# A change to a kernel

A Trainium2 kernel in Tile. Each change is traced through the code before it is run; then its result is given, and at the end why.

## The reference

~~~python
import numpy as np
import jax
import jax.numpy as jnp
def _softmax(x, axis=-1):
    return jax.nn.softmax(x, axis=axis)
def _gelu(x):
    return jax.nn.gelu(x, approximate=True)
def _silu(x):
    return jax.nn.silu(x)
def _sigmoid(x):
    return jax.nn.sigmoid(x)
def _layernorm(x, axis=-1, eps=1e-05):
    m = jnp.mean(x, axis=axis, keepdims=True)
    v = jnp.var(x, axis=axis, keepdims=True)
    return (x - m) / jnp.sqrt(v + eps)
def _scatter_add(tgt, idx, src, axis=0):
    return tgt.at[idx].add(src)
def _segment_sum(src, seg, n):
    return jax.ops.segment_sum(src, seg, n)
kernel_name = 'mk_flamingo_gated_d1_seqx_r2_f318de'
def setup_inputs(seed: int=0):
    np.random.seed(seed)
    _w = jnp.asarray
    def _rec_inputs():
        import jax
        import jax.numpy as jnp
        _rk = jax.random.key(seed)
        x = -0.000125 + 0.9999 * jax.random.normal(jax.random.fold_in(_rk, 1), (8, 512, 2048), jnp.float32)
        _lenS = 512 - jax.random.randint(jax.random.fold_in(_rk, 7), (8,), 0, max(1, 512 // 4) + 1, jnp.int32)
        _lenS2 = 512 - jax.random.randint(jax.random.fold_in(_rk, 8), (8,), 0, max(1, 512 // 4) + 1, jnp.int32)
        _ctx_4096P = jax.random.normal(jax.random.fold_in(_rk, 11), (8, 16, 2048), jnp.float32)
        _ctx_4096c = jax.random.dirichlet(jax.random.fold_in(_rk, 511), 0.3 * jnp.ones((16,), jnp.float32), (8, 512))
        _ctx_4096t = jnp.einsum('bsk,bkd->bsd', _ctx_4096c, _ctx_4096P)
        _ctx_4096t = _ctx_4096t * jax.lax.rsqrt(jnp.mean(jnp.square(_ctx_4096t)) + 1e-12) * 0.953939
        ctx_4096 = -1.52775e-05 + 0.999936 * (_ctx_4096t + 0.3 * jax.random.normal(jax.random.fold_in(_rk, 611), (8, 512, 2048), jnp.float32))
        _validS = jnp.arange(512)[None, :] < _lenS[:, None]
        _validS2 = jnp.arange(512)[None, :] < _lenS2[:, None]
        _causal = jnp.tril(jnp.ones((512, 512), dtype=bool))
        mask_Bx1x4096_ff1 = jnp.where(jnp.ones((8, 1, 2048), dtype=bool), 1.0, 0.0).astype(jnp.float32)
        _g = jax.random.normal(jax.random.fold_in(_rk, 9001), (2, 1), jnp.float32)
        _g = jnp.sign(_g) * jnp.maximum(jnp.abs(_g), 1.0) + (_g == 0) * 1.0
        g_xattn = _g[0]
        g_ffn = _g[1]
        return (x, ctx_4096, mask_Bx1x4096_ff1, g_xattn, g_ffn)
    x, ctx_4096, mask_Bx1x4096_ff1, g_xattn, g_ffn = _rec_inputs()
    def _L0_xattn_setup():
        import jax, jax.numpy as jnp
        import numpy as np
        W = 128
        H = 8
        D = 512
        DK = D // 2
        def _to_patches(x):
            b, d, s = x.shape
            np_ = s // W
            return x.reshape(b, d, np_, W).transpose(0, 2, 1, 3).reshape(b * np_, d, W)
        key = jax.random.key(seed)
        ks = jax.random.split(key, 10)
        B, S = (8, 2048)
        qk = jax.random.normal(ks[0], (B, D, S), dtype=jnp.float32)
        v = jax.random.normal(ks[1], (B, D, S), dtype=jnp.float32)
        masks = jnp.ones((B, 1, S), dtype=jnp.float32)
        sc = 1.0 / np.sqrt(D)
        Wq = jax.random.normal(ks[2], (DK, D), dtype=jnp.float32) * sc
        bq = jnp.zeros((DK,), dtype=jnp.float32)
        Wk = jax.random.normal(ks[3], (DK, D), dtype=jnp.float32) * sc
        bk = jnp.zeros((DK,), dtype=jnp.float32)
        Wv = jax.random.normal(ks[4], (DK, D), dtype=jnp.float32) * sc
        bv = jnp.zeros((DK,), dtype=jnp.float32)
        Wo = jax.random.normal(ks[5], (D, DK), dtype=jnp.float32) * (1.0 / np.sqrt(DK))
        bo = jnp.zeros((D,), dtype=jnp.float32)
        return dict(qk=qk, v=v, masks=masks, Wq=Wq, bq=bq, Wk=Wk, bk=bk, Wv=Wv, bv=bv, Wo=Wo, bo=bo)
    _L0_xattn_all = _L0_xattn_setup()
    _L0_xattn_in = {k: v for k, v in _L0_xattn_all.items() if k in ('Wq', 'bq', 'Wk', 'bk', 'Wv', 'bv', 'Wo', 'bo')}
    del _L0_xattn_all
    def _L0_ffn_setup():
        import jax, jax.numpy as jnp
        import numpy as np
        K_TOP = 8
        key = jax.random.key(seed)
        k1, k2, k3 = jax.random.split(key, 3)
        B, S, H, E = (4, 2048, 2048, 64)
        hidden_states = jax.random.normal(k1, (B, S, H), dtype=jnp.float32)
        router_weight = jax.random.normal(k2, (E, H), dtype=jnp.float32)
        router_bias = jnp.zeros((E,), dtype=jnp.float32)
        expert_bias = jax.random.normal(k3, (E, H), dtype=jnp.float32) * 0.1
        return {'hidden_states': hidden_states, 'router_weight': router_weight, 'router_bias': router_bias, 'expert_bias': expert_bias}
    _L0_ffn_all = _L0_ffn_setup()
    _L0_ffn_in = {k: v for k, v in _L0_ffn_all.items() if k in ('router_weight', 'router_bias', 'expert_bias')}
    del _L0_ffn_all
    return {'x': x, 'ctx_4096': ctx_4096, 'mask_Bx1x4096_ff1': mask_Bx1x4096_ff1, 'g_xattn': g_xattn, 'g_ffn': g_ffn, 'L0_xattn_Wq': _L0_xattn_in['Wq'], 'L0_xattn_bq': _L0_xattn_in['bq'], 'L0_xattn_Wk': _L0_xattn_in['Wk'], 'L0_xattn_bk': _L0_xattn_in['bk'], 'L0_xattn_Wv': _L0_xattn_in['Wv'], 'L0_xattn_bv': _L0_xattn_in['bv'], 'L0_xattn_Wo': _L0_xattn_in['Wo'], 'L0_xattn_bo': _L0_xattn_in['bo'], 'L0_ffn_router_weight': _L0_ffn_in['router_weight'], 'L0_ffn_router_bias': _L0_ffn_in['router_bias'], 'L0_ffn_expert_bias': _L0_ffn_in['expert_bias']}
def reference(x, ctx_4096, mask_Bx1x4096_ff1, g_xattn, g_ffn, L0_xattn_Wq, L0_xattn_bq, L0_xattn_Wk, L0_xattn_bk, L0_xattn_Wv, L0_xattn_bv, L0_xattn_Wo, L0_xattn_bo, L0_ffn_router_weight, L0_ffn_router_bias, L0_ffn_expert_bias):
    import jax
    import jax.numpy as jnp
    def _L0_xattn_ref(qk, v, masks, Wq, bq, Wk, bk, Wv, bv, Wo, bo):
        import jax, jax.numpy as jnp
        import numpy as np
        W = 128
        H = 8
        D = 512
        DK = D // 2
        def _to_patches(x):
            b, d, s = x.shape
            np_ = s // W
            return x.reshape(b, d, np_, W).transpose(0, 2, 1, 3).reshape(b * np_, d, W)
        B, _, S = qk.shape
        np_ = S // W
        qp = _to_patches(qk)
        vp = _to_patches(v)
        mp = _to_patches(masks)
        q = jnp.einsum('ed,bdw->bew', Wq, qp) + bq[:, None]
        k = jnp.einsum('ed,bdw->bew', Wk, qp) + bk[:, None]
        val = jnp.einsum('ed,bdw->bew', Wv, vp) + bv[:, None]
        BN = q.shape[0]
        dh = DK // H
        qh = q.reshape(BN, H, dh, W)
        kh = k.reshape(BN, H, dh, W)
        vh = val.reshape(BN, H, dh, W)
        scores = jnp.einsum('bhdi,bhdj->bhij', qh, kh) / jnp.sqrt(jnp.asarray(dh, qh.dtype))
        scores = jnp.where(mp[:, :, None, :] > 0, scores, jnp.asarray(-1000000000.0, scores.dtype))
        attn = jax.nn.softmax(scores, axis=-1)
        o = jnp.einsum('bhij,bhdj->bhdi', attn, vh).reshape(BN, DK, W)
        o = jax.nn.gelu(o, approximate=False)
        out = jnp.einsum('de,bew->bdw', Wo, o) + bo[:, None]
        out = out.reshape(B, np_, D, W).transpose(0, 2, 1, 3).reshape(B, D, S)
        out = out * masks
        return out
    def _L0_ffn_ref(hidden_states, router_weight, router_bias, expert_bias):
        import jax, jax.numpy as jnp
        import numpy as np
        K_TOP = 8
        B, S, H = hidden_states.shape
        E = router_weight.shape[0]
        T = B * S
        flat = hidden_states.reshape(T, H)
        logits = jnp.einsum('th,eh->te', flat, router_weight) + router_bias
        scores = jax.nn.softmax(logits, axis=-1)
        topk_w, topk_idx = jax.lax.top_k(scores, K_TOP)
        w_sum = topk_w.sum(axis=-1, keepdims=True)
        w_dense = jnp.zeros((T, E), dtype=scores.dtype).at[jnp.arange(T)[:, None], topk_idx].add(topk_w)
        bias_mix = jnp.einsum('te,eh->th', w_dense, expert_bias)
        out = flat * w_sum + bias_mix
        return out.reshape(B, S, H)
    x = x + jnp.tanh(g_xattn[0]) * _L0_xattn_ref(_layernorm(x, axis=-1), ctx_4096, mask_Bx1x4096_ff1, L0_xattn_Wq, L0_xattn_bq, L0_xattn_Wk, L0_xattn_bk, L0_xattn_Wv, L0_xattn_bv, L0_xattn_Wo, L0_xattn_bo)
    x = x + jnp.tanh(g_ffn[0]) * _L0_ffn_ref(_layernorm(x, axis=-1), L0_ffn_router_weight, L0_ffn_router_bias, L0_ffn_expert_bias)
    return x
~~~

## The kernel

This version passes the check below.

~~~python
import math
from contextlib import ExitStack
import concourse.bass as bass
import concourse.tile as tile
from concourse import mybir
from concourse.masks import make_identity
from concourse._compat import with_exitstack
F32 = mybir.dt.float32
BF16 = mybir.dt.bfloat16
AF = mybir.ActivationFunctionType
ALU = mybir.AluOpType
AX = mybir.AxisListType
PSUM = bass.MemoryType.PSUM
P = 128
EPS = 1e-5
NEG = -1e9
def bf16_terms(value, n):
    import ml_dtypes
    terms = []
    for _ in range(n):
        t = float(ml_dtypes.bfloat16(value))
        terms.append(t)
        value -= t
    assert value == 0.0
    return terms
@with_exitstack
def flamingo_gated_kernel(
    ctx: ExitStack,
    tc: tile.TileContext,
    x: bass.AP,
    c: bass.AP,
    masks: bass.AP,
    g_xattn: bass.AP,
    g_ffn: bass.AP,
    wqT: bass.AP,
    bq: bass.AP,
    wkT: bass.AP,
    bk: bass.AP,
    wvT: bass.AP,
    bv: bass.AP,
    woT: bass.AP,
    bo: bass.AP,
    rwT: bass.AP,
    rb: bass.AP,
    eb: bass.AP,
    out: bass.AP,
):
    nc = tc.nc
    B, D, S = x.shape
    DK = wqT.shape[1]
    E = eb.shape[0]
    H = 8
    DH = DK // H
    W = P
    NM = D // P
    NE = DK // P
    HR = P // DH
    CW = 512
    NCH = S // CW
    NPC = CW // W
    NHALF = 2
    PH = NPC // NHALF
    HW = PH * W
    NST = S // 512
    NK = S // P
    scale = 1.0 / math.sqrt(DH)
    const = ctx.enter_context(tc.tile_pool(name="const", bufs=1))
    xpool = ctx.enter_context(tc.tile_pool(name="xpool", bufs=6))
    p2 = ctx.enter_context(tc.tile_pool(name="p2", bufs=2))
    small = ctx.enter_context(tc.tile_pool(name="small", bufs=3))
    ps_sc = ctx.enter_context(tc.tile_pool(name="ps_sc", bufs=2, space=PSUM))
    ps_tr = ctx.enter_context(tc.tile_pool(name="ps_tr", bufs=2, space=PSUM))
    ps_mm = ctx.enter_context(tc.tile_pool(name="ps_mm", bufs=3, space=PSUM))
    ps_av = ctx.enter_context(tc.tile_pool(name="ps_av", bufs=1, space=PSUM))
    def load_x(b):
        tiles = []
        for m in range(NM):
            xt = xpool.tile([P, S], F32, tag="x", name=f"x_{b}_{m}")
            nc.sync.dma_start(xt, x[b, m * P : (m + 1) * P, :])
            tiles.append(xt)
        return tiles
    xs_next = load_x(0)
    wq_sb = const.tile([P, NM, DK], F32, name="wq_sb")
    wk_sb = const.tile([P, NM, DK], F32, name="wk_sb")
    wv_sb = const.tile([P, NM, DK], F32, name="wv_sb")
    for t, src in ((wq_sb, wqT), (wk_sb, wkT), (wv_sb, wvT)):
        nc.scalar.dma_start(t, src.rearrange("(m p) e -> p m e", p=P))
    wo_sb = const.tile([P, NE, D], F32, name="wo_sb")
    nc.scalar.dma_start(wo_sb, woT.rearrange("(t p) d -> p t d", p=P))
    rw_sb = const.tile([P, NK, E], F32, name="rw_sb")
    nc.scalar.dma_start(rw_sb, rwT.rearrange("(k p) e -> p k e", p=P))
    eb_sb = const.tile([E, S], F32, name="eb_sb")
    nc.scalar.dma_start(eb_sb, eb)
    bq_sb = const.tile([P, NE], F32, name="bq_sb")
    bk_sb = const.tile([P, NE], F32, name="bk_sb")
    bo_sb = const.tile([P, NM], F32, name="bo_sb")
    with nc.allow_non_contiguous_dma(reason="short bias vectors onto partitions"):
        nc.scalar.dma_start(bq_sb, bq.rearrange("(t p) -> p t", p=P))
        nc.scalar.dma_start(bk_sb, bk.rearrange("(t p) -> p t", p=P))
        nc.scalar.dma_start(bo_sb, bo.rearrange("(t p) -> p t", p=P))
    bv_sb = const.tile([P, DK], F32, name="bv_sb")
    nc.scalar.dma_start(bv_sb, bv.partition_broadcast(P))
    rb_sb = const.tile([P, E], F32, name="rb_sb")
    nc.scalar.dma_start(rb_sb, rb.partition_broadcast(P))
    gates = const.tile([P, 2], F32, name="gates")
    nc.scalar.dma_start(gates[:, 0:1], g_xattn.partition_broadcast(P))
    nc.scalar.dma_start(gates[:, 1:2], g_ffn.partition_broadcast(P))
    tgates = const.tile([P, 2], F32, name="tgates")
    nc.scalar.activation(tgates, gates, AF.Tanh)
    bqs_sb = const.tile([P, NE], F32, name="bqs_sb")
    nc.vector.tensor_scalar_mul(bqs_sb, bq_sb, scale)
    ident = const.tile([P, P], F32, name="ident")
    make_identity(nc, ident)
    eps_sb = const.tile([P, 1], F32, name="eps_sb")
    nc.vector.memset(eps_sb, EPS)
    negw = const.tile([P, P], BF16, name="negw")
    nc.vector.memset(negw, 0.0)
    for i, t in enumerate(bf16_terms(NEG, 3)):
        nc.vector.memset(negw[32 * i : 32 * i + 1, :], t)
    kblk = []
    for hf in range(NHALF):
        kb = const.tile([P, NE, PH, HR, W], F32, name=f"kblk{hf}")
        nc.gpsimd.memset(kb, 0.0)
        kblk.append(kb)
    def rstd_of(mv, name):
        r = small.tile([P, NM], F32, tag="rstd", name=name)
        nc.scalar.activation(r, mv[:, :, 1], AF.Sqrt, bias=eps_sb)
        nc.vector.reciprocal(r, r)
        return r
    for b in range(B):
        xs = xs_next
        mv1 = small.tile([P, NM, 2], F32, tag="mv1", name=f"mv1_{b}")
        for m in range(NM):
            st = small.tile([P, NST, 6], F32, tag="st1", name=f"st1_{b}_{m}")
            for i in range(NST):
                nc.vector.bn_stats(st[:, i, :], xs[m][:, i * 512 : (i + 1) * 512])
            nc.vector.bn_aggr(mv1[:, m, :], st)
        rs1 = rstd_of(mv1, f"rs1_{b}")
        st2 = [
            small.tile([P, NCH, 6], F32, tag=f"st2_{m}", name=f"st2_{b}_{m}", bufs=2)
            for m in range(NM)
        ]
        for ch in range(NCH):
            cs = slice(ch * CW, (ch + 1) * CW)
            n = f"{b}_{ch}"
            cx = p2.tile([P, NM, CW], F32, tag="cx", name=f"cx_{n}")
            nc.sync.dma_start(cx, c[b, :, cs].rearrange("(m p) s -> p m s", p=P))
            mk = p2.tile([P, CW], F32, tag="mk", name=f"mk_{n}")
            nc.sync.dma_start(mk, masks[b, :, cs].to_broadcast([P, CW]))
            m01 = p2.tile([P, CW], F32, tag="m01", name=f"m01_{n}")
            nc.vector.tensor_scalar(m01, mk, 0.0, None, ALU.is_gt)
            mneg = p2.tile([P, CW], BF16, tag="mneg", name=f"mneg_{n}")
            nc.vector.tensor_scalar(mneg, m01, -1.0, 1.0, ALU.mult, ALU.add)
            xn = p2.tile([P, NM, CW], F32, tag="xn", name=f"xn_{n}")
            for m in range(NM):
                nc.vector.tensor_scalar(
                    xn[:, m, :], xs[m][:, cs], mv1[:, m, 0:1], rs1[:, m : m + 1],
                    ALU.subtract, ALU.mult,
                )
            qs = p2.tile([P, NE, CW], F32, tag="qs", name=f"qs_{n}")
            for t in range(NE):
                ts = slice(t * P, (t + 1) * P)
                pq = ps_mm.tile([P, CW], F32, tag="mm", name=f"pq_{n}_{t}")
                for m in range(NM):
                    nc.tensor.matmul(
                        pq, wq_sb[:, m, ts], xn[:, m, :], start=(m == 0), stop=(m == NM - 1)
                    )
                nc.scalar.activation(
                    qs[:, t, :], pq, AF.Identity, bias=bqs_sb[:, t : t + 1], scale=scale
                )
                pk = ps_mm.tile([P, CW], F32, tag="mm", name=f"pk_{n}_{t}")
                for m in range(NM):
                    nc.tensor.matmul(
                        pk, wk_sb[:, m, ts], xn[:, m, :], start=(m == 0), stop=(m == NM - 1)
                    )
                for hf in range(NHALF):
                    hs = slice(hf * HW, (hf + 1) * HW)
                    for r in range(HR):
                        rows = slice(r * DH, (r + 1) * DH)
                        nc.vector.scalar_tensor_tensor(
                            kblk[hf][rows, t, :, r, :],
                            pk[rows, hs].rearrange("p (a w) -> p a w", w=W),
                            bk_sb[rows, t : t + 1],
                            m01[rows, hs].rearrange("p (a w) -> p a w", w=W),
                            ALU.add,
                            ALU.mult,
                        )
            vT = p2.tile([P, NPC, DK], F32, tag="vT", name=f"vT_{n}")
            for hp in range(NPC // 2):
                pv = ps_mm.tile([P, 2, DK], F32, tag="mm", name=f"pv_{n}_{hp}")
                for i in range(2):
                    a = 2 * hp + i
                    for m in range(NM):
                        nc.tensor.matmul(
                            pv[:, i, :], cx[:, m, a * W : (a + 1) * W], wv_sb[:, m, :],
                            start=(m == 0), stop=(m == NM - 1),
                        )
                nc.vector.tensor_tensor(
                    vT[:, 2 * hp : 2 * hp + 2, :], pv,
                    bv_sb[:, None, :].to_broadcast([P, 2, DK]), ALU.add,
                )
            o = p2.tile([P, NE, CW], F32, tag="o", name=f"o_{n}")
            for a in range(NPC):
                hf, ah = a // PH, a % PH
                ws = slice(a * W, (a + 1) * W)
                at = p2.tile([P, H, W], F32, tag="at", name=f"at_{n}_{a}")
                nmx = small.tile([P, H], F32, tag="nmx", name=f"nmx_{n}_{a}")
                rsum = small.tile([P, H], F32, tag="rsum", name=f"rsum_{n}_{a}")
                for t in range(NE):
                    sc = ps_sc.tile([P, HR, W], F32, tag="sc", name=f"sc_{n}_{a}_{t}")
                    nc.tensor.matmul(
                        sc, negw, mneg[:, None, ws].to_broadcast([P, HR, W]),
                        start=True, stop=False,
                    )
                    nc.tensor.matmul(
                        sc, qs[:, t, ws], kblk[hf][:, t, ah, :, :], start=False, stop=True
                    )
                    nc.vector.tensor_reduce(
                        nmx[:, t * HR : (t + 1) * HR], sc, AX.X, ALU.max, negate=True
                    )
                    for r in range(HR):
                        h = t * HR + r
                        nc.scalar.activation(
                            at[:, h, :], sc[:, r, :], AF.Exp,
                            bias=nmx[:, h : h + 1], accum_out=rsum[:, h : h + 1],
                        )
                nc.vector.reciprocal(rsum, rsum)
                nc.gpsimd.tensor_tensor(
                    at, at, rsum[:, :, None].to_broadcast([P, H, W]), ALU.mult
                )
                atT = p2.tile([P, H, W], F32, tag="atT", name=f"atT_{n}_{a}")
                for t in range(NE):
                    pt = ps_tr.tile([P, HR, W], F32, tag="tr", name=f"pt_{n}_{a}_{t}")
                    for r in range(HR):
                        nc.tensor.transpose(pt[:, r, :], at[:, t * HR + r, :], ident)
                    nc.scalar.copy(atT[:, t * HR : (t + 1) * HR, :], pt)
                pa = ps_av.tile([P, NE, W], F32, tag="av", name=f"pa_{n}_{a}")
                for t in range(NE):
                    for r in range(HR):
                        h = t * HR + r
                        nc.tensor.matmul(
                            pa[r * DH : (r + 1) * DH, t, :],
                            vT[:, a, h * DH : (h + 1) * DH],
                            atT[:, h, :],
                            start=True,
                            stop=True,
                        )
                nc.vector.tensor_copy(o[:, :, ws], pa)
            nc.scalar.activation(o, o, AF.Gelu)
            for m in range(NM):
                po = ps_mm.tile([P, CW], F32, tag="mm", name=f"po_{n}_{m}")
                for t in range(NE):
                    nc.tensor.matmul(
                        po, wo_sb[:, t, m * P : (m + 1) * P], o[:, t, :],
                        start=(t == 0), stop=(t == NE - 1),
                    )
                tmp = p2.tile([P, CW], F32, tag="tmp", name=f"tmp_{n}_{m}")
                nc.vector.scalar_tensor_tensor(
                    tmp, po, bo_sb[:, m : m + 1], mk, ALU.add, ALU.mult
                )
                nc.vector.scalar_tensor_tensor(
                    xs[m][:, cs], tmp, tgates[:, 0:1], xs[m][:, cs], ALU.mult, ALU.add
                )
                nc.vector.bn_stats(st2[m][:, ch, :], xs[m][:, cs])
        if b + 1 < B:
            xs_next = load_x(b + 1)
        mv2 = small.tile([P, NM, 2], F32, tag="mv2", name=f"mv2_{b}")
        for m in range(NM):
            nc.vector.bn_aggr(mv2[:, m, :], st2[m])
        rs2 = rstd_of(mv2, f"rs2_{b}")
        for m in range(NM):
            n = f"{b}_{m}"
            x2 = p2.tile([P, S], F32, tag="x2", name=f"x2_{n}")
            nc.vector.tensor_scalar(
                x2, xs[m], mv2[:, m, 0:1], rs2[:, m : m + 1], ALU.subtract, ALU.mult
            )
            pl = ps_mm.tile([P, E], F32, tag="mm", name=f"pl_{n}")
            for k4 in range(NK // 4):
                px = ps_tr.tile([P, 4, P], F32, tag="tr", name=f"px_{n}_{k4}")
                for i in range(4):
                    k = 4 * k4 + i
                    nc.tensor.transpose(px[:, i, :], x2[:, k * P : (k + 1) * P], ident)
                x2T = p2.tile([P, 4, P], F32, tag="x2T", name=f"x2T_{n}_{k4}", bufs=3)
                nc.scalar.copy(x2T, px)
                for i in range(4):
                    k = 4 * k4 + i
                    nc.tensor.matmul(
                        pl, x2T[:, i, :], rw_sb[:, k, :], start=(k == 0), stop=(k == NK - 1)
                    )
            lg = small.tile([P, E], F32, tag="lg", name=f"lg_{n}")
            nc.vector.tensor_tensor(lg, pl, rb_sb, ALU.add)
            nm = small.tile([P, 1], F32, tag="nm", name=f"nm_{n}")
            nc.vector.tensor_reduce(nm, lg, AX.X, ALU.max, negate=True)
            es = small.tile([P, 1], F32, tag="es", name=f"es_{n}")
            nc.scalar.activation(lg, lg, AF.Exp, bias=nm, accum_out=es)
            nc.vector.reciprocal(es, es)
            nc.vector.tensor_scalar_mul(lg, lg, es)
            top = small.tile([P, 8], F32, tag="top", name=f"top_{n}")
            nc.vector.max(top, lg)
            rest = small.tile([P, E], F32, tag="rest", name=f"rest_{n}")
            nc.vector.match_replace(rest, top, lg, 0.0)
            nc.vector.tensor_tensor(rest, lg, rest, ALU.subtract)
            wsum = small.tile([P, 1], F32, tag="wsum", name=f"wsum_{n}")
            nc.vector.tensor_reduce(wsum, top, AX.X, ALU.add)
            pw = ps_tr.tile([E, P], F32, tag="tr", name=f"pw_{n}")
            nc.tensor.transpose(pw, rest, ident)
            wT = small.tile([E, P], F32, tag="wT", name=f"wT_{n}")
            nc.scalar.copy(wT, pw)
            for j in range(S // 512):
                js = slice(j * 512, (j + 1) * 512)
                pb = ps_mm.tile([P, 512], F32, tag="mm", name=f"pb_{n}_{j}")
                nc.tensor.matmul(pb, wT, eb_sb[:, js], start=True, stop=True)
                nc.vector.scalar_tensor_tensor(
                    x2[:, js], x2[:, js], wsum, pb, ALU.mult, ALU.add
                )
            nc.vector.scalar_tensor_tensor(
                xs[m], x2, tgates[:, 1:2], xs[m], ALU.mult, ALU.add
            )
            nc.sync.dma_start(out[b, m * P : (m + 1) * P, :], xs[m])
_TRANSPOSED = ["L0_xattn_Wq", "L0_xattn_Wk", "L0_xattn_Wv", "L0_xattn_Wo", "L0_ffn_router_weight"]
_INS = [
    "x", "ctx_4096", "mask_Bx1x4096_ff1", "g_xattn", "g_ffn",
    "L0_xattn_Wq", "L0_xattn_bq", "L0_xattn_Wk", "L0_xattn_bk", "L0_xattn_Wv", "L0_xattn_bv",
    "L0_xattn_Wo", "L0_xattn_bo",
    "L0_ffn_router_weight", "L0_ffn_router_bias", "L0_ffn_expert_bias",
]
_OUT = ((8, 512, 2048), "float32")
def kernel(**inputs):
    import numpy as np
    import concourse.bacc as bacc
    from concourse.bass_utils import run_bass_kernel_spmd
    nc = bacc.Bacc("TRN2", target_bir_lowering=False, num_devices=1)
    arrays, args = {}, []
    for name in _INS:
        a = np.asarray(inputs[name])
        a = np.ascontiguousarray(a.T if name in _TRANSPOSED else a)
        arrays[f"in_{name}"] = a
        args.append(
            nc.dram_tensor(f"in_{name}", a.shape, mybir.dt.from_np(a.dtype), kind="ExternalInput").ap()
        )
    shape, dtype = _OUT
    res = nc.dram_tensor(
        "out_dram", shape, mybir.dt.from_np(np.dtype(dtype)), kind="ExternalOutput"
    ).ap()
    with tile.TileContext(nc) as tc:
        flamingo_gated_kernel(tc, *args, res)
    r = run_bass_kernel_spmd(nc, [arrays], core_ids=[0])
    return r.results[0]["out_dram"]
~~~

## The check

Each version is built for the chip and then run in the instruction-level simulator with its race detector on. The run must end, and the outputs must be finite and agree with the reference within bounds. A version can fail by a data race, a semaphore race, a deadlock, NaN or inf, wrong values, a read of memory that it has not written, or a refusal by the build. The simulator fills memory that was never written with NaN and refuses most reads of bytes that still belong to an earlier tile. Tile gives a tile its slot at its first write; tiles of one tag take their slots in the order in which the code first writes them, while other ready work may be reordered; a deadlock over slots is found when the kernel is built.

## Change 1, to the kernel above

~~~diff
--- before.py
+++ after.py
@@ -65,21 +65,20 @@
     NK = S // P
     scale = 1.0 / math.sqrt(DH)
     const = ctx.enter_context(tc.tile_pool(name="const", bufs=1))
-    xpool = ctx.enter_context(tc.tile_pool(name="xpool", bufs=6))
+    xpool = ctx.enter_context(tc.tile_pool(name="xpool", bufs=8))
     p2 = ctx.enter_context(tc.tile_pool(name="p2", bufs=2))
     small = ctx.enter_context(tc.tile_pool(name="small", bufs=3))
     ps_sc = ctx.enter_context(tc.tile_pool(name="ps_sc", bufs=2, space=PSUM))
     ps_tr = ctx.enter_context(tc.tile_pool(name="ps_tr", bufs=2, space=PSUM))
     ps_mm = ctx.enter_context(tc.tile_pool(name="ps_mm", bufs=3, space=PSUM))
     ps_av = ctx.enter_context(tc.tile_pool(name="ps_av", bufs=1, space=PSUM))
-    def load_x(b):
-        tiles = []
-        for m in range(NM):
-            xt = xpool.tile([P, S], F32, tag="x", name=f"x_{b}_{m}")
-            nc.sync.dma_start(xt, x[b, m * P : (m + 1) * P, :])
-            tiles.append(xt)
-        return tiles
-    xs_next = load_x(0)
+    xs = {}
+    def load_x(b, m):
+        xt = xpool.tile([P, S], F32, tag="x", name=f"x_{b}_{m}")
+        nc.sync.dma_start(xt, x[b, m * P : (m + 1) * P, :])
+        xs[b, m] = xt
+    for m in range(NM):
+        load_x(0, m)
     wq_sb = const.tile([P, NM, DK], F32, name="wq_sb")
     wk_sb = const.tile([P, NM, DK], F32, name="wk_sb")
     wv_sb = const.tile([P, NM, DK], F32, name="wv_sb")
@@ -111,8 +110,6 @@
     nc.vector.tensor_scalar_mul(bqs_sb, bq_sb, scale)
     ident = const.tile([P, P], F32, name="ident")
     make_identity(nc, ident)
-    eps_sb = const.tile([P, 1], F32, name="eps_sb")
-    nc.vector.memset(eps_sb, EPS)
     negw = const.tile([P, P], BF16, name="negw")
     nc.vector.memset(negw, 0.0)
     for i, t in enumerate(bf16_terms(NEG, 3)):
@@ -123,172 +120,202 @@
         nc.gpsimd.memset(kb, 0.0)
         kblk.append(kb)
     def rstd_of(mv, name):
+        v = small.tile([P, NM], F32, tag="var", name=f"v{name}")
+        nc.vector.tensor_scalar(v, mv[:, :, 1], EPS, None, ALU.add)
         r = small.tile([P, NM], F32, tag="rstd", name=name)
-        nc.scalar.activation(r, mv[:, :, 1], AF.Sqrt, bias=eps_sb)
+        nc.scalar.activation(r, v, AF.Sqrt)
         nc.vector.reciprocal(r, r)
+        y = small.tile([P, NM], F32, tag="newton", name=f"y{name}")
+        nc.vector.tensor_tensor(y, r, r, ALU.mult)
+        nc.vector.tensor_tensor(y, y, v, ALU.mult)
+        nc.vector.tensor_scalar(y, y, -0.5, 1.5, ALU.mult, ALU.add)
+        nc.vector.tensor_tensor(r, r, y, ALU.mult)
         return r
-    for b in range(B):
-        xs = xs_next
-        mv1 = small.tile([P, NM, 2], F32, tag="mv1", name=f"mv1_{b}")
+    ln1, ln2 = {}, {}
+    def stats_x(b):
+        mv = small.tile([P, NM, 2], F32, tag="mv1", name=f"mv1_{b}")
         for m in range(NM):
             st = small.tile([P, NST, 6], F32, tag="st1", name=f"st1_{b}_{m}")
             for i in range(NST):
-                nc.vector.bn_stats(st[:, i, :], xs[m][:, i * 512 : (i + 1) * 512])
-            nc.vector.bn_aggr(mv1[:, m, :], st)
-        rs1 = rstd_of(mv1, f"rs1_{b}")
-        st2 = [
+                nc.vector.bn_stats(st[:, i, :], xs[b, m][:, i * 512 : (i + 1) * 512])
+            nc.vector.bn_aggr(mv[:, m, :], st)
+        ln1[b] = mv, rstd_of(mv, f"rs1_{b}")
+        ln2[b] = [
             small.tile([P, NCH, 6], F32, tag=f"st2_{m}", name=f"st2_{b}_{m}", bufs=2)
             for m in range(NM)
         ]
-        for ch in range(NCH):
-            cs = slice(ch * CW, (ch + 1) * CW)
-            n = f"{b}_{ch}"
-            cx = p2.tile([P, NM, CW], F32, tag="cx", name=f"cx_{n}")
-            nc.sync.dma_start(cx, c[b, :, cs].rearrange("(m p) s -> p m s", p=P))
-            mk = p2.tile([P, CW], F32, tag="mk", name=f"mk_{n}")
-            nc.sync.dma_start(mk, masks[b, :, cs].to_broadcast([P, CW]))
-            m01 = p2.tile([P, CW], F32, tag="m01", name=f"m01_{n}")
-            nc.vector.tensor_scalar(m01, mk, 0.0, None, ALU.is_gt)
+    loaded, made = {}, {}
+    def load_chunk(b, ch):
+        cs = slice(ch * CW, (ch + 1) * CW)
+        cx = p2.tile([P, NM, CW], F32, tag="cx", name=f"cx_{b}_{ch}")
+        nc.sync.dma_start(cx, c[b, :, cs].rearrange("(m p) s -> p m s", p=P))
+        mk = p2.tile([P, CW], F32, tag="mk", name=f"mk_{b}_{ch}")
+        nc.sync.dma_start(mk, masks[b, :, cs].to_broadcast([P, CW]))
+        loaded[b, ch] = cx, mk
+    def project_steps(b, ch):
+        cs = slice(ch * CW, (ch + 1) * CW)
+        n = f"{b}_{ch}"
+        cx, mk = loaded.pop((b, ch))
+        t = {}
+        def norm():
+            t["m01"] = p2.tile([P, CW], F32, tag="m01", name=f"m01_{n}")
+            nc.vector.tensor_scalar(t["m01"], mk, 0.0, None, ALU.is_gt)
             mneg = p2.tile([P, CW], BF16, tag="mneg", name=f"mneg_{n}")
-            nc.vector.tensor_scalar(mneg, m01, -1.0, 1.0, ALU.mult, ALU.add)
-            xn = p2.tile([P, NM, CW], F32, tag="xn", name=f"xn_{n}")
+            nc.vector.tensor_scalar(mneg, t["m01"], -1.0, 1.0, ALU.mult, ALU.add)
+            mv, rs = ln1[b]
+            t["xn"] = p2.tile([P, NM, CW], F32, tag="xn", name=f"xn_{n}", bufs=1)
             for m in range(NM):
                 nc.vector.tensor_scalar(
-                    xn[:, m, :], xs[m][:, cs], mv1[:, m, 0:1], rs1[:, m : m + 1],
+                    t["xn"][:, m, :], xs[b, m][:, cs], mv[:, m, 0:1], rs[:, m : m + 1],
                     ALU.subtract, ALU.mult,
                 )
+            vT = p2.tile([P, NPC, DK], F32, tag="vT", name=f"vT_{n}")
             qs = p2.tile([P, NE, CW], F32, tag="qs", name=f"qs_{n}")
-            for t in range(NE):
-                ts = slice(t * P, (t + 1) * P)
-                pq = ps_mm.tile([P, CW], F32, tag="mm", name=f"pq_{n}_{t}")
+            o = p2.tile([P, NE, CW], F32, tag="o", name=f"o_{n}")
+            t["vT"], t["qs"] = vT, qs
+            made[b, ch] = mk, mneg, qs, vT, o
+        def values(hp):
+            pv = ps_mm.tile([P, 2, DK], F32, tag="mm", name=f"pv_{n}_{hp}")
+            for i in range(2):
+                a = 2 * hp + i
                 for m in range(NM):
                     nc.tensor.matmul(
-                        pq, wq_sb[:, m, ts], xn[:, m, :], start=(m == 0), stop=(m == NM - 1)
+                        pv[:, i, :], cx[:, m, a * W : (a + 1) * W], wv_sb[:, m, :],
+                        start=(m == 0), stop=(m == NM - 1),
                     )
-                nc.scalar.activation(
-                    qs[:, t, :], pq, AF.Identity, bias=bqs_sb[:, t : t + 1], scale=scale
-                )
-                pk = ps_mm.tile([P, CW], F32, tag="mm", name=f"pk_{n}_{t}")
+            nc.vector.tensor_tensor(
+                t["vT"][:, 2 * hp : 2 * hp + 2, :], pv,
+                bv_sb[:, None, :].to_broadcast([P, 2, DK]), ALU.add,
+            )
+        def queries(e):
+            pq = ps_mm.tile([P, CW], F32, tag="mm", name=f"pq_{n}_{e}")
+            for m in range(NM):
+                nc.tensor.matmul(
+                    pq, wq_sb[:, m, e * P : (e + 1) * P], t["xn"][:, m, :],
+                    start=(m == 0), stop=(m == NM - 1),
+                )
+            nc.scalar.activation(
+                t["qs"][:, e, :], pq, AF.Identity, bias=bqs_sb[:, e : e + 1], scale=scale
+            )
+        def keys(hf):
+            hs = slice(hf * HW, (hf + 1) * HW)
+            pk = ps_mm.tile([P, NE, PH, W], F32, tag="mm", name=f"pk_{n}_{hf}")
+            for e in range(NE):
                 for m in range(NM):
                     nc.tensor.matmul(
-                        pk, wk_sb[:, m, ts], xn[:, m, :], start=(m == 0), stop=(m == NM - 1)
+                        pk[:, e, :, :], wk_sb[:, m, e * P : (e + 1) * P], t["xn"][:, m, hs],
+                        start=(m == 0), stop=(m == NM - 1),
                     )
-                for hf in range(NHALF):
-                    hs = slice(hf * HW, (hf + 1) * HW)
-                    for r in range(HR):
-                        rows = slice(r * DH, (r + 1) * DH)
-                        nc.vector.scalar_tensor_tensor(
-                            kblk[hf][rows, t, :, r, :],
-                            pk[rows, hs].rearrange("p (a w) -> p a w", w=W),
-                            bk_sb[rows, t : t + 1],
-                            m01[rows, hs].rearrange("p (a w) -> p a w", w=W),
-                            ALU.add,
-                            ALU.mult,
-                        )
-            vT = p2.tile([P, NPC, DK], F32, tag="vT", name=f"vT_{n}")
-            for hp in range(NPC // 2):
-                pv = ps_mm.tile([P, 2, DK], F32, tag="mm", name=f"pv_{n}_{hp}")
-                for i in range(2):
-                    a = 2 * hp + i
-                    for m in range(NM):
-                        nc.tensor.matmul(
-                            pv[:, i, :], cx[:, m, a * W : (a + 1) * W], wv_sb[:, m, :],
-                            start=(m == 0), stop=(m == NM - 1),
-                        )
-                nc.vector.tensor_tensor(
-                    vT[:, 2 * hp : 2 * hp + 2, :], pv,
-                    bv_sb[:, None, :].to_broadcast([P, 2, DK]), ALU.add,
-                )
-            o = p2.tile([P, NE, CW], F32, tag="o", name=f"o_{n}")
-            for a in range(NPC):
-                hf, ah = a // PH, a % PH
-                ws = slice(a * W, (a + 1) * W)
-                at = p2.tile([P, H, W], F32, tag="at", name=f"at_{n}_{a}")
-                nmx = small.tile([P, H], F32, tag="nmx", name=f"nmx_{n}_{a}")
-                rsum = small.tile([P, H], F32, tag="rsum", name=f"rsum_{n}_{a}")
-                for t in range(NE):
-                    sc = ps_sc.tile([P, HR, W], F32, tag="sc", name=f"sc_{n}_{a}_{t}")
-                    nc.tensor.matmul(
-                        sc, negw, mneg[:, None, ws].to_broadcast([P, HR, W]),
-                        start=True, stop=False,
+            for e in range(NE):
+                for r in range(HR):
+                    rows = slice(r * DH, (r + 1) * DH)
+                    nc.vector.scalar_tensor_tensor(
+                        kblk[hf][rows, e, :, r, :],
+                        pk[rows, e, :, :],
+                        bk_sb[rows, e : e + 1],
+                        t["m01"][rows, hs].rearrange("p (a w) -> p a w", w=W),
+                        ALU.add,
+                        ALU.mult,
                     )
-                    nc.tensor.matmul(
-                        sc, qs[:, t, ws], kblk[hf][:, t, ah, :, :], start=False, stop=True
-                    )
-                    nc.vector.tensor_reduce(
-                        nmx[:, t * HR : (t + 1) * HR], sc, AX.X, ALU.max, negate=True
-                    )
-                    for r in range(HR):
-                        h = t * HR + r
-                        nc.scalar.activation(
-                            at[:, h, :], sc[:, r, :], AF.Exp,
-                            bias=nmx[:, h : h + 1], accum_out=rsum[:, h : h + 1],
-                        )
-                nc.vector.reciprocal(rsum, rsum)
-                nc.gpsimd.tensor_tensor(
-                    at, at, rsum[:, :, None].to_broadcast([P, H, W]), ALU.mult
-                )
-                atT = p2.tile([P, H, W], F32, tag="atT", name=f"atT_{n}_{a}")
-                for t in range(NE):
-                    pt = ps_tr.tile([P, HR, W], F32, tag="tr", name=f"pt_{n}_{a}_{t}")
-                    for r in range(HR):
-                        nc.tensor.transpose(pt[:, r, :], at[:, t * HR + r, :], ident)
-                    nc.scalar.copy(atT[:, t * HR : (t + 1) * HR, :], pt)
-                pa = ps_av.tile([P, NE, W], F32, tag="av", name=f"pa_{n}_{a}")
-                for t in range(NE):
-                    for r in range(HR):
-                        h = t * HR + r
-                        nc.tensor.matmul(
-                            pa[r * DH : (r + 1) * DH, t, :],
-                            vT[:, a, h * DH : (h + 1) * DH],
-                            atT[:, h, :],
-                            start=True,
-                            stop=True,
-                        )
-                nc.vector.tensor_copy(o[:, :, ws], pa)
-            nc.scalar.activation(o, o, AF.Gelu)
+        return [
+            lambda: (norm(), values(0), queries(0)),
+            lambda: (values(1), queries(1)),
+            lambda: keys(0),
+            lambda: keys(1),
+        ]
+    def softmax(b, ch, a):
+        _, mneg, qs, _, _ = made[b, ch]
+        n = f"{b}_{ch}_{a}"
+        ws = slice(a * W, (a + 1) * W)
+        at = p2.tile([P, H, W], F32, tag="at", name=f"at_{n}")
+        nmx = small.tile([P, H], F32, tag="nmx", name=f"nmx_{n}")
+        rsum = small.tile([P, H], F32, tag="rsum", name=f"rsum_{n}")
+        for e in range(NE):
+            sc = ps_sc.tile([P, HR, W], F32, tag="sc", name=f"sc_{n}_{e}")
+            nc.tensor.matmul(
+                sc, negw, mneg[:, None, ws].to_broadcast([P, HR, W]), start=True, stop=False
+            )
+            nc.tensor.matmul(
+                sc, qs[:, e, ws], kblk[a // PH][:, e, a % PH, :, :], start=False, stop=True
+            )
+            nc.vector.tensor_reduce(
+                nmx[:, e * HR : (e + 1) * HR], sc, AX.X, ALU.max, negate=True
+            )
+            for r in range(HR):
+                h = e * HR + r
+                nc.scalar.activation(
+                    at[:, h, :], sc[:, r, :], AF.Exp,
+                    bias=nmx[:, h : h + 1], accum_out=rsum[:, h : h + 1],
+                )
+        nc.vector.reciprocal(rsum, rsum)
+        nc.gpsimd.tensor_tensor(at, at, rsum[:, :, None].to_broadcast([P, H, W]), ALU.mult)
+        return at
+    def weigh(b, ch, a, at):
+        _, _, _, vT, o = made[b, ch]
+        n = f"{b}_{ch}_{a}"
+        atT = p2.tile([P, H, W], F32, tag="atT", name=f"atT_{n}")
+        for e in range(NE):
+            pt = ps_tr.tile([P, HR, W], F32, tag="tr", name=f"pt_{n}_{e}")
+            for r in range(HR):
+                nc.tensor.transpose(pt[:, r, :], at[:, e * HR + r, :], ident)
+            nc.scalar.copy(atT[:, e * HR : (e + 1) * HR, :], pt)
+        pa = ps_av.tile([P, NE, W], F32, tag="av", name=f"pa_{n}")
+        for h in range(H):
+            e, r = h // HR, h % HR
+            nc.tensor.matmul(
+                pa[r * DH : (r + 1) * DH, e, :], vT[:, a, h * DH : (h + 1) * DH], atT[:, h, :],
+                start=True, stop=True,
+            )
+        nc.vector.tensor_copy(o[:, :, a * W : (a + 1) * W], pa)
+    def attended(b, ch):
+        cs = slice(ch * CW, (ch + 1) * CW)
+        n = f"{b}_{ch}"
+        mk, _, _, _, o = made.pop((b, ch))
+        nc.scalar.activation(o, o, AF.Gelu)
+        for m in range(NM):
+            po = ps_mm.tile([P, CW], F32, tag="mm", name=f"po_{n}_{m}")
+            for e in range(NE):
+                nc.tensor.matmul(
+                    po, wo_sb[:, e, m * P : (m + 1) * P], o[:, e, :],
+                    start=(e == 0), stop=(e == NE - 1),
+                )
+            tmp = p2.tile([P, CW], F32, tag="tmp", name=f"tmp_{n}_{m}")
+            nc.vector.scalar_tensor_tensor(tmp, po, bo_sb[:, m : m + 1], mk, ALU.add, ALU.mult)
+            xc = xs[b, m][:, cs]
+            nc.vector.scalar_tensor_tensor(xc, tmp, tgates[:, 0:1], xc, ALU.mult, ALU.add)
+            nc.vector.bn_stats(ln2[b][m][:, ch, :], xc)
+    def expert_steps(b):
+        t = {}
+        NG = 4
+        def start():
+            mv = small.tile([P, NM, 2], F32, tag="mv2", name=f"mv2_{b}")
             for m in range(NM):
-                po = ps_mm.tile([P, CW], F32, tag="mm", name=f"po_{n}_{m}")
-                for t in range(NE):
-                    nc.tensor.matmul(
-                        po, wo_sb[:, t, m * P : (m + 1) * P], o[:, t, :],
-                        start=(t == 0), stop=(t == NE - 1),
-                    )
-                tmp = p2.tile([P, CW], F32, tag="tmp", name=f"tmp_{n}_{m}")
-                nc.vector.scalar_tensor_tensor(
-                    tmp, po, bo_sb[:, m : m + 1], mk, ALU.add, ALU.mult
-                )
-                nc.vector.scalar_tensor_tensor(
-                    xs[m][:, cs], tmp, tgates[:, 0:1], xs[m][:, cs], ALU.mult, ALU.add
-                )
-                nc.vector.bn_stats(st2[m][:, ch, :], xs[m][:, cs])
-        if b + 1 < B:
-            xs_next = load_x(b + 1)
-        mv2 = small.tile([P, NM, 2], F32, tag="mv2", name=f"mv2_{b}")
-        for m in range(NM):
-            nc.vector.bn_aggr(mv2[:, m, :], st2[m])
-        rs2 = rstd_of(mv2, f"rs2_{b}")
-        for m in range(NM):
+                nc.vector.bn_aggr(mv[:, m, :], ln2[b][m])
+            t["ln"] = mv, rstd_of(mv, f"rs2_{b}")
+        def route(m, g):
             n = f"{b}_{m}"
-            x2 = p2.tile([P, S], F32, tag="x2", name=f"x2_{n}")
-            nc.vector.tensor_scalar(
-                x2, xs[m], mv2[:, m, 0:1], rs2[:, m : m + 1], ALU.subtract, ALU.mult
-            )
-            pl = ps_mm.tile([P, E], F32, tag="mm", name=f"pl_{n}")
-            for k4 in range(NK // 4):
-                px = ps_tr.tile([P, 4, P], F32, tag="tr", name=f"px_{n}_{k4}")
-                for i in range(4):
-                    k = 4 * k4 + i
-                    nc.tensor.transpose(px[:, i, :], x2[:, k * P : (k + 1) * P], ident)
-                x2T = p2.tile([P, 4, P], F32, tag="x2T", name=f"x2T_{n}_{k4}", bufs=3)
-                nc.scalar.copy(x2T, px)
-                for i in range(4):
-                    k = 4 * k4 + i
-                    nc.tensor.matmul(
-                        pl, x2T[:, i, :], rw_sb[:, k, :], start=(k == 0), stop=(k == NK - 1)
-                    )
-            lg = small.tile([P, E], F32, tag="lg", name=f"lg_{n}")
-            nc.vector.tensor_tensor(lg, pl, rb_sb, ALU.add)
+            if g == 0:
+                mv, rs = t["ln"]
+                t["x2"] = p2.tile([P, S], F32, tag="x2", name=f"x2_{n}", bufs=1)
+                nc.vector.tensor_scalar(
+                    t["x2"], xs[b, m], mv[:, m, 0:1], rs[:, m : m + 1], ALU.subtract, ALU.mult
+                )
+                t["lg"] = small.tile([P, E], F32, tag="lg", name=f"lg_{n}")
+            px = ps_tr.tile([P, NG, P], F32, tag="tr", name=f"px_{n}_{g}")
+            for i in range(NG):
+                k = NG * g + i
+                nc.tensor.transpose(px[:, i, :], t["x2"][:, k * P : (k + 1) * P], ident)
+            x2T = p2.tile([P, NG, P], F32, tag="x2T", name=f"x2T_{n}_{g}")
+            nc.scalar.copy(x2T, px)
+            pl = ps_mm.tile([P, E], F32, tag="mm", name=f"pl_{n}_{g}")
+            for i in range(NG):
+                nc.tensor.matmul(
+                    pl, x2T[:, i, :], rw_sb[:, NG * g + i, :], start=(i == 0), stop=(i == NG - 1)
+                )
+            nc.vector.tensor_tensor(t["lg"], pl, rb_sb if g == 0 else t["lg"], ALU.add)
+        def mix(m):
+            n = f"{b}_{m}"
+            lg, x2 = t["lg"], t["x2"]
             nm = small.tile([P, 1], F32, tag="nm", name=f"nm_{n}")
             nc.vector.tensor_reduce(nm, lg, AX.X, ALU.max, negate=True)
             es = small.tile([P, 1], F32, tag="es", name=f"es_{n}")
@@ -313,10 +340,52 @@
                 nc.vector.scalar_tensor_tensor(
                     x2[:, js], x2[:, js], wsum, pb, ALU.mult, ALU.add
                 )
-            nc.vector.scalar_tensor_tensor(
-                xs[m], x2, tgates[:, 1:2], xs[m], ALU.mult, ALU.add
-            )
-            nc.sync.dma_start(out[b, m * P : (m + 1) * P, :], xs[m])
+            xt = xs.pop((b, m))
+            nc.vector.scalar_tensor_tensor(xt, x2, tgates[:, 1:2], xt, ALU.mult, ALU.add)
+            nc.sync.dma_start(out[b, m * P : (m + 1) * P, :], xt)
+            if b + 2 < B:
+                load_x(b + 2, m)
+        steps = [start]
+        for m in range(NM):
+            steps += [lambda m=m, g=g: route(m, g) for g in range(NK // NG)]
+            steps.append(lambda m=m: mix(m))
+        return steps
+    chunks = [(b, ch) for b in range(B) for ch in range(NCH)]
+    load_chunk(*chunks[0])
+    load_chunk(*chunks[1])
+    stats_x(0)
+    for m in range(NM):
+        load_x(1, m)
+    for step in project_steps(*chunks[0]):
+        step()
+    before, experts = None, []
+    def finish(patch):
+        weigh(*patch)
+        b, ch, a, _ = patch
+        if a == NPC - 1:
+            attended(b, ch)
+            if ch == NCH - 1:
+                experts.extend(expert_steps(b))
+    for i, (b, ch) in enumerate(chunks):
+        if i + 2 < len(chunks):
+            load_chunk(*chunks[i + 2])
+        steps = []
+        for a in range(NPC):
+            at = softmax(b, ch, a)
+            if a == 0 and i + 1 < len(chunks):
+                steps = project_steps(*chunks[i + 1])
+                if chunks[i + 1][1] == 0:
+                    stats_x(chunks[i + 1][0])
+            if steps:
+                steps.pop(0)()
+            for _ in range(min(2, len(experts))):
+                experts.pop(0)()
+            if before is not None:
+                finish(before)
+            before = (b, ch, a, at)
+    finish(before)
+    for step in experts:
+        step()
 _TRANSPOSED = ["L0_xattn_Wq", "L0_xattn_Wk", "L0_xattn_Wv", "L0_xattn_Wo", "L0_ffn_router_weight"]
 _INS = [
     "x", "ctx_4096", "mask_Bx1x4096_ff1", "g_xattn", "g_ffn",
~~~

### Trace

1. The hunks in order:
   - `xpool` goes from 6 to 8 slots; `load_x(b, m)` fills a dict `xs[b, m]`.
   - `eps_sb` goes; `rstd_of` adds EPS on VectorE, takes Sqrt, and applies a Newton step (tags `var`, `newton`).
   - The batch body is split into `stats_x`, `load_chunk`, `project_steps` (`norm`, `values`, `queries`, `keys`), `softmax`, `weigh`, `attended` and `expert_steps`. `xn` and `x2` get `bufs=1`, and `x2T` drops from 3 to 2.
   - `pk` is now one tile per half, `[P, NE, PH, W]`. `pl` is one tile per group, summed into `lg` in SBUF.
   - A driver interleaves chunk i's softmax, chunk i+1's projection, the expert steps, and the previous patch's `weigh`.

2. Space, per partition.
   - const: wq, wk, wv 12288; wo 4096; rw 4096; eb 8192; bv 1024; rb 256; ident 512; negw 256; kblk 16384; six short tiles at 32 B, 192. Sum 47296.
   - xpool: 8 x 8192 = 65536.
   - p2: cx 16384, mk 4096, m01 4096, mneg 2048, xn 8192, qs 8192, vT 8192, o 8192, at 8192, atT 8192, tmp 4096, x2 8192, x2T 4096. Sum 92160.
   - small: three slots of 1472 B (mv1, mv2, st1, var, rstd, newton, nmx, rsum, lg, rest, top, nm, es, wsum, wT) are 4416, plus st2 at 4 x 2 x 96 = 768. Sum 5184.
   - The total is 210176 B. The Trainium skill's SBUF page gives about 208 KiB usable, 212992 B. The old version needs 16384 less for x, 18432 more in p2, 192 less in small and 32 more for `eps_sb`, which is 212064. The new one is smaller, so it fits. PSUM stays 2+2+3+1 = 8 banks.

3. Does `keys` overwrite `kblk` while chunk i still needs it? In iteration i, `steps.pop(0)()` runs after `softmax(b, ch, a)`. Step 2, `keys(0)`, runs at a=2; `kblk[0]` is read through `kblk[a // PH]` only at a=0 and 1. `keys(1)` runs at a=3, after softmax a=3, the last reader of `kblk[1]`. All four steps are traced before iteration i+1. Tile orders the write after read. Off-diagonal zeros stay, since only `[rows, e, :, r, :]` is written.

4. `pk` layout: 2 x 2 x 128 fp32 = 2 KiB, one bank. `pk[:, e, :, :]` receives 256 columns of `xn[:, m, hs]`, so element (a, w) is patch 2*hf+a, matching `kblk[..., a % PH, ...]`. The e=1 `start` clears the bank's bits, but e=0's four matmuls are complete by then and its data stays; the Trainium skill's PSUM page says bits, not data, are cleared. The output view is 3-D against a 2-D moving operand. Both name 256 contiguous elements per partition, within one bank. Whether the builder compares ranks is not shown; the counts and hardware patterns are legal.

5. `mk` with 2 slots is the tight place. `load_chunk(chunks[i+2])` is emitted at the top of iteration i, but `mk_{i-1}` is last read in `attended(i-1)`, emitted at the end of a=0 of iteration i. So `mk_{i+1}` cannot land before `attended(i-1)`, while `norm(i+1)`, which reads it, is traced before `attended(i-1)`. Is that a cycle? `attended(i-1)` needs `po` slots in tag `mm`, after `pv_{i+1,0}` and `pq_{i+1,0}` in write order.
   - `pq` needs `xn_{i+1}`, made from `xs`, `mv`, `rs`, without `mk`; `qs_{i+1}` takes `qs_{i-1}`'s slot, whose last reader is softmax (i-1, 3), already traced.
   - `pv` needs `cx_{i+1}` and drains to `vT_{i+1}`, whose slot is freed by `weigh(i-1, 3)`. That needs `tr`, `av`, `at` and `atT`, and no `mm` tile.
   - In the projection of chunk i+1, only `m01`, `mneg` and later `keys` wait for `mk_{i+1}`, and nothing `attended(i-1)` needs follows those.

   The graph has no cycle; VectorE's stream only needs `m01` reordered behind ready work, which the scheduler may do. On the sync queue, `cx_{i+1}` precedes `mk_{i+1}` in trace order, and `attended(i-1)` needs no later load.

6. Can expert steps close a cycle with `pv` held? At a=0 of chunk 1 of batch b+1 the pops are routes 6 and 7; at chunk 2 they are step 14 (route) and step 15 (`mix(2)`). `px` tiles free once copied to `x2T`, and `x2T` frees by `pl`. With `pv` holding one `mm` slot, two remain for `pq`, `pl`, `pb`, each drained by VectorE or ScalarE with no tie to `weigh`. Then `pt` gets its `tr` slot, `weigh` runs and `pv` drains. No cycle.

7. Are x tiles there in time? `expert_steps` gives 1 + 4 x 5 = 21 steps, appended at a=0 of (b+1, 0) after that trip's pops. Pops: 6 in chunk 0, 8 in chunk 1, 7 of 8 possible in chunk 2. All end before (b+1, 3), a=0, where `stats_x(b+2)` reads `xs[b+2, m]`. Each `load_x(b + 2, m)` follows the `out` store of `x_{b,m}`, so it takes that slot out of 8. `stats_x` runs before the first projection step, so `ln1` is set. For b=6, 7 no load is made. The last batch's steps run in the final loop.

8. In-place updates of x: `norm(b, ch)` reads columns ch before `attended(b, ch)` writes them, and `stats_x(b)` reads the whole tile in (b-1, 3), before `attended(b, 0)`. `start` runs after `attended(b, 3)`, so `ln2[b]` is full.

9. Other slots. `at` k reuses k-2's slot, whose `weigh` is already traced. `xn` (`bufs=1`) is rewritten at a=0 after `keys(1)` of the previous iteration. `x2` (`bufs=1`) is rewritten after `mix(m)`. `rstd`, 3 slots: rs1_0, rs1_1, rs2_0, then rs1_2 at (1, 3) replaces rs1_0, last read by norm (0, 3) in iteration (0, 2). rs2_1 at (2, 0) replaces rs1_1, last read in (1, 2). `st2`, 2 slots, spans two batches. `mneg_{i+1}` replaces `mneg_{i-1}`, finished with softmax (i-1, 3).

10. Arithmetic: y = 1.5 - 0.5 r²v and r·y is the Newton step for 1/sqrt(v), with v including EPS. For `lg`, g=0 writes pl + rb and later groups add pl to `lg`, covering k = 0..15 through `NG * g + i`. Every byte is written before its first read. `m=m, g=g` bind the loop values; `mix` reads `t["lg"]` and `t["x2"]` before the next `route(m, 0)` replaces them.

11. No fault was found. The riskiest access is `norm(i+1)` reading `mk_{i+1}` from a slot freed only by the later-traced `attended(i-1)`. It closes because `t["xn"]` and `pv` depend only on `xs`, `ln1` and `cx`. The remaining doubts are that slot order and the rank of `pk[:, e, :, :]`. The forecast is a pass.

Verdict before the run: it passes the check (chance of passing: 85 in 100).

### Result

The version passed the check.

## Why change 1 passed

A near version gave wrong values:

~~~text
output 0 (8, 512, 2048): relative error 1.058e-01 (under 2e-2 is asked for); farthest at (5, 137, 332): 0.2448137104511261 for -0.14560766518115997
~~~

From that version to this one:

~~~diff
--- before.py
+++ after.py
@@ -188,26 +188,29 @@
                 bv_sb[:, None, :].to_broadcast([P, 2, DK]), ALU.add,
             )
-        def project(w, e, name):
-            pp = ps_mm.tile([P, CW], F32, tag="mm", name=f"{name}_{n}_{e}")
+        def queries(e):
+            pq = ps_mm.tile([P, CW], F32, tag="mm", name=f"pq_{n}_{e}")
             for m in range(NM):
                 nc.tensor.matmul(
-                    pp, w[:, m, e * P : (e + 1) * P], t["xn"][:, m, :],
+                    pq, wq_sb[:, m, e * P : (e + 1) * P], t["xn"][:, m, :],
                     start=(m == 0), stop=(m == NM - 1),
                 )
-            return pp
-        def queries(e):
             nc.scalar.activation(
-                t["qs"][:, e, :], project(wq_sb, e, "pq"), AF.Identity,
-                bias=bqs_sb[:, e : e + 1], scale=scale,
-            )
-        def keys(e):
-            pk = project(wk_sb, e, "pk")
-            for hf in range(NHALF):
-                hs = slice(hf * HW, (hf + 1) * HW)
+                t["qs"][:, e, :], pq, AF.Identity, bias=bqs_sb[:, e : e + 1], scale=scale
+            )
+        def keys(hf):
+            hs = slice(hf * HW, (hf + 1) * HW)
+            pk = ps_mm.tile([P, NE, PH, W], F32, tag="mm", name=f"pk_{n}_{hf}")
+            for e in range(NE):
+                for m in range(NM):
+                    nc.tensor.matmul(
+                        pk[:, e, :, :], wk_sb[:, m, e * P : (e + 1) * P], t["xn"][:, m, hs],
+                        start=(m == 0), stop=(m == NM - 1),
+                    )
+            for e in range(NE):
                 for r in range(HR):
                     rows = slice(r * DH, (r + 1) * DH)
                     nc.vector.scalar_tensor_tensor(
                         kblk[hf][rows, e, :, r, :],
-                        pk[rows, hs].rearrange("p (a w) -> p a w", w=W),
+                        pk[rows, e, :, :],
                         bk_sb[rows, e : e + 1],
                         t["m01"][rows, hs].rearrange("p (a w) -> p a w", w=W),
@@ -216,7 +219,7 @@
                     )
         return [
-            lambda: (norm(), values(0)),
-            lambda: (values(1), queries(0)),
-            lambda: (queries(1), keys(0)),
+            lambda: (norm(), values(0), queries(0)),
+            lambda: (values(1), queries(1)),
+            lambda: keys(0),
             lambda: keys(1),
         ]
~~~

The easiest break is `kblk`. It has one copy per half, yet chunk i+1's keys are written into it while chunk i is still being attended. The driver traces `softmax(b, ch, a)` before `steps.pop(0)()`, so the third step lands after softmax a=2 and the fourth after a=3. `kblk[a // PH]` reads half 0 at a=0, 1 and half 1 at a=2, 3. Here `keys(hf)` fills only `kblk[hf]`: `keys(0)` at a=2 touches a finished half, and `keys(1)` follows the last reader.

In the near version the third step was `queries(1), keys(0)` with `keys(e)`. Its `for hf in range(NHALF)` also wrote `kblk[1]` for e=0, before softmax a=3 of chunk i. Heads 0 to 3 of that patch then met the next chunk's keys. Tile keeps the traced order of these conflicting accesses to `kblk`, so they do not race, and the numbers stay finite: relative error 1.058e-01.

The farthest column, 332, lies in patch 2, whose softmax was already traced. Likely the damage spread there through the second layernorm and the router, which both work over the whole row. The rule comes from the code: in a buffer with one copy, trace order decides which value a read gets.

On a chip. No chip run of this version is shown, and a pass in the simulator leaves that open.

The trace in hindsight. The forecast was right. Step 3 decided it: it placed `keys(0)` at a=2 and `keys(1)` at a=3 against the halves that `kblk[a // PH]` reads. Recounted: 47296 + 65536 + 92160 + 5184 = 210176 B; the old version's 212064 B; and 21 expert steps popped as 6, 8 and 7. Step 11 ranked `mk` as the riskiest access, while the near run shows the `kblk` order of step 3 to be the place that broke. The pass settles two open doubts, both about the build: the rank of `pk[:, e, :, :]` in step 4, left there as not shown, and the slot order of `mk` in step 5.

To carry over. When a software pipeline refills a buffer with a single copy between its readers, list for each refill step every part it writes and check that the last reader of each part is traced earlier. Split the step along the axis by which readers finish, here the half and not the head group.
